# A change to a kernel

A Trainium2 kernel in raw Bass. Each change is traced through the code before it is run; then its result is given, and at the end why.

## The inputs

From the reference program:

~~~python
kernel_name = 'mk_gnn_resnorm_d2_gnn_r32_2c7373'
~~~

The reference program's inputs, by name, type and shape:

~~~text
x: float32 [3125, 256]
src: int32 [50000]
dst: int32 [50000]
edge_attr_3: float32 [50000, 3]
edge_weight: float32 [50000]
L0_gnn_Wn: float32 [3, 256, 256]
L0_gnn_bn: float32 [3, 256]
L0_gnn_Ws: float32 [3, 256, 256]
L0_gnn_bs: float32 [3, 256]
L1_gnn_W: float32 [256, 256]
L1_gnn_a_src: float32 [8, 32]
L1_gnn_a_dst: float32 [8, 32]
L1_gnn_edge_W: float32 [256, 3]
L1_gnn_edge_b: float32 [256]
L1_gnn_bias: float32 [256]
~~~

## The kernel

This version passes the check below. Parts that the changes do not touch are left out, as marked.

~~~python
from contextlib import ExitStack
import numpy as np
import concourse.bass as bass
from concourse import mybir
F32 = mybir.dt.float32
BF16 = mybir.dt.bfloat16
I32 = mybir.dt.int32
ALU = mybir.AluOpType
ACT = mybir.ActivationFunctionType
X = mybir.AxisListType.X
P = 128
SHIFT = 7
N = 3125
D = 256
E = 50000
HOPS = 3
HEADS = 8
HD = D // HEADS
EF = 3
NW = 26
HI = 32
USED = (N + P - 1) // P
EP = 125
EC = E // EP
U = 8
NC = 416
assert EP * EC == E and EC % U == 0 and NC % 16 == 0 and NC % U == 0 and NW % 2 == 0
assert NC >= (E + USED * (P - 1)) // P and NW * P >= N
REC = 8
HX = D + HEADS
NB = NC // 16
LAG = 2
BIG = 1.0e38
EPS = 1e-5
def build(nc, x, src, dst, edge_attr, edge_weight, Wn, bn, Ws, bs, W, a_src, a_dst, edge_W, edge_b, bias, out,
          debug=()):
    dbg = dict(debug)
    with ExitStack() as ctx:
        def sb(name, shape, dt=F32, where=ctx):
            return where.enter_context(nc.sbuf_tensor(name, shape, dt))
        def sem(name):
            return ctx.enter_context(nc.semaphore(name))
        def dram(name, shape):
            return nc.dram_tensor(name, shape, F32, kind="Internal").ap()
        rows_dram = [dram("rows_by_src", [P * NC, REC]), dram("rows_by_dst", [P * NC, REC])]
        h_dram = [dram("h_even", [NW * P, D]), dram("h_odd", [NW * P, D])]
# ... lines 47 to 50 left out
        identf = sb("identf", [P, P])
# ... lines 52 to 61 left out
        wT = sb("wT", [P, 2 * HOPS + 1, 2, D])
        bias6 = sb("bias6", [6, HOPS, D], BF16)
        ew36 = sb("ew36", [36, D], BF16)
        onesb = sb("onesb", [6, P], BF16)
# ... lines 66 to 74 left out
        TERMS = 2 * EP + P + 1
# ... lines 76 to 86 left out
        BW = HOPS * D
# ... lines 88 to 112 left out
        acc = sb("acc", [P, NW, HX])
        hcur = sb("hcur", [P, NW, D])
        x0 = sb("x0", [P, NW, HX])
        stg = sb("stg", [P, 2, 2 * D])
        stgT = sb("stgT", [P, 2, 2 * D])
        elu = sb("elu", [P, 2, 2 * D])
# ... lines 119 to 143 left out
        bank = [ctx.enter_context(nc.psum_tensor(f"bank{i}", [P, 512], F32)) for i in range(8)]
# ... lines 145 to 158 left out
        s_d = sem("vector_step")
# ... lines 160 to 178 left out
        s_x = sem("x_loaded")
# ... lines 180 to 184 left out
        s_x0z = sem("x_tail_cleared")
        s_clr = sem("acc_cleared")
        s_g = [sem(f"rows_gathered{i}") for i in range(U)]
        s_oneh = sem("onehot_made")
        s_mm = sem("chunk_summed")
        s_add = sem("chunk_added")
        s_stg = sem("window_staged")
        s_stT = sem("window_transposed")
        s_stTs = sem("window_transpose_stored")
        s_lin = sem("window_multiplied")
        s_ea = sem("elu_parts")
        s_em = sem("elu_min")
        s_new = sem("window_done")
        s_hst = sem("h_stored")
        s_ln = sem("layer_norm_step")
        s_sq = sem("layer_norm_root")
        s_ss = sem("s_gathered")
        s_eaT = sem("features_transposed")
# ... lines 203 to 220 left out
        s_dbg = sem("dbg")
        def nodes(t, cols=None):
            return t.rearrange("(w p) d -> p w d", p=P)
        def windows(engine, row, c, n):
            return nc.values_load_multi_w_load_instructions(
                row[0:1, bass.ds(c, n)], engines=(engine,), min_val=0, max_val=NW - 1,
                skip_runtime_bounds_check_because="a count of the USED windows, less one")[1]
        groups = EC // U
        def split(eng, parts, full, sem_, q):
            for i in range(3):
                nc.vector.tensor_copy(parts[i], full).then_inc(sem_, 1)
                eng.wait_ge(sem_, q + 2 * i + 1)
                if i < 2:
                    nc.vector.tensor_tensor(full, full, parts[i], ALU.subtract).then_inc(sem_, 1)
                    eng.wait_ge(sem_, q + 2 * i + 2)
        def turn(k):
            return k if k < HOPS else k + 1
        FULLW = N // P
        zero_tile = ohlo[:, 0:NC * REC * 2 // P, :].bitcast(F32).rearrange("p a b -> p (a b)")
        LN_STEPS = 6
        AL_ENDS = 6
        AL_CARRY = 17
        dotT = dot[:, :, :].rearrange("p (b c) h -> p b (c h)", b=NB)
        sdeT = sde[:, :, :].rearrange("p (b c) h -> p b (c h)", b=NB)
        brk3 = brk.rearrange("p (b e) -> p b e", b=NB)
        block = ctx.enter_context(nc.Block())
        @block.sync
        def _(sp):
# ... lines 249 to 266 left out
            for a in range(3):
                sp.dma_start(bias6[2 * a:2 * a + 2, :, :], b_parts[:, a, :, :]).then_inc(s_small, 16)
            sp.wait_ge(s_split, 11)
            for a in range(3):
# ... lines 271 to 282 left out
                sp.dma_start(recs[k][:, 0:NC, :], rows_dram[k].rearrange("(p c) k -> p c k", p=P)).then_inc(s_back, 16)
            sp.wait_ge(s_x0z, 2)
            for t in (x0, hcur):
                sp.dma_start(t[:, 0:FULLW, 0:D], x[0:FULLW * P, :].rearrange("(w p) d -> p w d", p=P)).then_inc(s_x, 16)
                sp.dma_start(t[0:N - FULLW * P, FULLW, 0:D], x[FULLW * P:N, :]).then_inc(s_x, 16)
            for k in range(HOPS - 1):
                sp.wait_ge(s_new, NW * (k + 1))
                sp.dma_start(nodes(h_dram[k]), hcur[:, :, :]).then_inc(s_hst, 16)
            sp.wait_ge(s_new, NW * (HOPS + 1))
            sp.dma_start(nodes(hh_dram), x0[:, :, 0:D]).then_inc(s_hst, 16)
            sp.wait_ge(s_ln, LN_STEPS + 2)
            sp.dma_start(nodes(ss_dram), s_src[:, :, :]).then_inc(s_hst, 16)
            sp.wait_ge(s_al, AL_ENDS)
            sp.dma_start(edge_dram, ends[:, :, :].rearrange("p b k -> p (b k)")).then_inc(s_end, 16)
            sp.wait_ge(s_end, 16)
# ... lines 298 to 302 left out
            for c in range(16):
                sp.dma_start(cin[c * HEADS:(c + 1) * HEADS, :, :].rearrange("p b k -> p (b k)"),
                             carry_dram[:, c * NB * 2:(c + 1) * NB * 2]).then_inc(s_end, 16)
            sp.wait_ge(s_ln, 2 * LN_STEPS + 6)
            sp.dma_start(out[0:FULLW * P, :].rearrange("(w p) d -> p w d", p=P), hcur[:, 0:FULLW, :]).then_inc(s_out, 16)
            sp.dma_start(out[FULLW * P:N, :], hcur[0:N - FULLW * P, FULLW, :]).then_inc(s_out, 16)
            sp.wait_ge(s_out, 32)
        @block.gpsimd
        def _(pool):
            pool.memset(identf[:, :], 0.0).then_inc(s_lane, 1)
            pool.memset(ones[:, :], 1.0).then_inc(s_lane, 1)
            pool.iota(iota_i[:, :], [[1, NC]], base=0, channel_multiplier=0).then_inc(s_lane, 1)
            pool.iota(lane_i[:, :], [[1, 1]], base=0, channel_multiplier=1).then_inc(s_lane, 1)
            pool.wait_ge(s_lane, 4)
            pool.affine_select(out=identf[:, :], in_=identf[:, :], compare_op=ALU.not_equal, fill=1.0, base=0,
                               pattern=[[-1, P]], channel_multiplier=1).then_inc(s_lane, 1)
            pool.affine_select(out=tri[:, :], in_=ones[:, :], compare_op=ALU.is_gt, fill=0.0, base=0,
                               pattern=[[-1, P]], channel_multiplier=1).then_inc(s_lane, 1)
            pool.affine_select(out=triu[:, :], in_=ones[:, :], compare_op=ALU.is_gt, fill=0.0, base=0,
                               pattern=[[1, P]], channel_multiplier=-1).then_inc(s_lane, 1)
            pool.wait_ge(s_fill, 1 + 32)
            pool.wait_ge(s_rec, 6)
            for k in range(2):
                with pool.Fori(0, groups // 2) as t:
                    for h in range(2):
                        g = 2 * t + h
                        pool.wait_ge(s_leave, g + groups * k + 1)
                        pool.wait_ge(s_pos, g + groups * k + 1)
                        pool.nop(nofuse=True)
                        for j in range(U):
                            pool.indirect_dma_start(
# ... lines 334 to 336 left out
                                in_offset=None).then_inc(s_scat[h], 16)
            def gather(p, t, table, ring, first):
                for j in range(U):
                    if ring is not None and not first:
                        pool.wait_ge(s_mm, ring * NC + (t - 1) * U + j + 1)
                        pool.nop(nofuse=True)
                    if j % 4 == 0:
                        pool.wait_ge(s_idx, p * (2 * NC // U + 2) + 2 * t + j // 4 + 1)
                        pool.nop(nofuse=True)
                    o = gath[:, j, :] if ring is not None else gath[:, j, 0:HEADS]
                    pool.indirect_dma_start(
                        out=o, out_offset=None, in_=table,
                        in_offset=bass.IndirectOffsetOnAxis(ap=idx[:, j:j + 1], axis=0)).then_inc(s_g[j], 16)
            for k in range(HOPS):
                if k >= 1:
                    pool.wait_ge(s_hst, 16 * k)
                gather(k, 0, x if k == 0 else h_dram[k - 1], k, k == 0)
                with pool.Fori(1, NC // U) as t:
                    gather(k, t, x if k == 0 else h_dram[k - 1], k, False)
            pool.wait_ge(s_hst, 16 * (HOPS + 1))
            pool.nop(nofuse=True)
            with pool.Fori(0, NC // U) as t:
                gather(HOPS, t, ss_dram, None, False)
            gather(HOPS + 1, 0, hh_dram, HOPS, False)
            with pool.Fori(1, NC // U) as t:
                gather(HOPS + 1, t, hh_dram, HOPS, False)
        @block.tensor
        def _(pe):
# ... lines 365 to 374 left out
            for k in range(2):
                def count(t, start, stop):
                    pe.wait_ge(s_oh, k * (groups + 1) + t + 2)
                    for j in range(0, U, 4):
                        i = pe.matmul(bank[0][:, :], ohhi[0:EP, bass.ds(t * U + j, 4), :].rearrange("p c k -> p (c k)"),
                                      ohlo[0:EP, bass.ds(t * U + j, 4), :].rearrange("p c k -> p (c k)"),
                                      start=start and j == 0, stop=stop and j == U - 4, skip_group_check=True)
                    return i
                pe.wait_ge(s_wT, 2 * HOPS + 1)
                count(0, True, False)
                with pe.Fori(1, groups - 1) as t:
                    count(t, False, False)
                count(groups - 1, False, True).then_inc(s_hist, 1)
                pe.wait_ge(s_part, 4 * k + 4)
                pe.matmul(bank[1][0:HI, 0:P], fold[:, :], blocks[:, :], start=True, stop=True).then_inc(s_sum, 1)
# ... lines 390 to 398 left out
                def spread(t, s, n, cold):
# ... lines 400 to 416 left out
                    yield
                def rank_step(t, first, last=False):
                    for s in range(2):
                        n = 2 * (groups * k + t) + s
                        pe.wait_ge(s_hiTs, n + 1)
                        if not first:
                            pe.wait_ge(s_rank, n - 1)
                        ahead = iter(()) if last and s else spread(t + s, 1 - s, n + 1, first and s == 0)
                        for half in range(2):
                            pe.wait_ge(s_tab, (EC // 2 + 1) * k + U // 2 * t + 2 * s + half + 1)
                            for j in (2 * half, 2 * half + 1):
                                pe.matmul(bank[7 * s][0:EP, j * P:(j + 1) * P], ohhiT[:, 4 * s + j, :],
                                          table[:, half, :], start=True, stop=True,
                                          skip_group_check=True).then_inc(s_look, 1)
                            for j in (2 * half, 2 * half + 1):
                                c = t * U + 4 * s + j
                                i = pe.matmul(bank[2][0:HI, 0:P],
                                              ohhi[0:EP, bass.ds(c, 1), :].rearrange("p c k -> p (c k)"),
                                              ohlo[0:EP, bass.ds(c, 1), :].rearrange("p c k -> p (c k)"),
                                              start=False, stop=False, skip_group_check=True)
                            i.then_inc(s_upd, 1)
                            next(ahead, None)
                for _ in spread(0, 0, 2 * groups * k, k == 0):
                    pass
                rank_step(0, k == 0)
                with pe.Fori(1, groups - 1) as t:
                    rank_step(t, False)
                rank_step(groups - 1, False, True)
            pe.wait_ge(s_rank, 4 * groups)
            def sum_chunks(k, t, first):
                for j in range(U):
                    n = k * NC + t * U + j
                    pe.wait_ge(s_g[j], 16 * (turn(k) * (NC // U) + t + 1))
                    pe.wait_ge(s_oneh, n + 1)
                    if not (first and j < 4):
                        pe.wait_ge(s_add, n - 3)
                    pe.matmul(bank[j % 4][:, 0:D], onehot[:, j % 4, :], gath[:, j, :], start=True,
                              stop=True).then_inc(s_mm, 1)
            def dense(k, t, first):
                parts = 4 if k < HOPS else 2
                for s in range(2):
                    n = k * NW + 2 * t + s
                    pe.wait_ge(s_stg, n + 1)
                    if not first:
                        pe.wait_ge(s_stTs, n - 1)
                    for q in range(parts):
                        i = pe.transpose(bank[4 + s][:, q * P:(q + 1) * P], stg[:, s, q * P:(q + 1) * P], identf[:, :])
                    i.then_inc(s_stT, 1)
                for s in range(2):
                    n = k * NW + 2 * t + s
                    pe.wait_ge(s_stTs, n + 1)
                    if not first:
                        pe.wait_ge(s_new, n - 1)
                    for q in range(parts):
                        i = pe.matmul(bank[6 + s][:, 0:D], stgT[:, s, q * P:(q + 1) * P],
                                      wT[:, 2 * k + q // 2, q % 2, :], start=q == 0, stop=k == HOPS and q == parts - 1)
                    if k < HOPS:
                        i = pe.matmul(bank[6 + s][:, 0:D], onesb[:, :], bias6[:, k, :], start=False, stop=True)
                    i.then_inc(s_lin, 1)
            pe.wait_ge(s_small, 16 * (2 * HOPS + 5 + 12))
            for k in range(HOPS):
                sum_chunks(k, 0, k == 0)
                with pe.Fori(1, NC // U) as t:
                    sum_chunks(k, t, False)
                dense(k, 0, k == 0)
                with pe.Fori(1, NW // 2) as t:
                    dense(k, t, False)
            dense(HOPS, 0, False)
            with pe.Fori(1, NW // 2) as t:
                dense(HOPS, t, False)
            def transpose_features(g, s):
                pe.wait_ge(s_fst, g + 1)
                pe.wait_ge(s_fsl, g + 1)
                pe.nop(nofuse=True)
                for j in range(4):
                    i = pe.transpose(bank[s][0:36, 0:2 * P].bitcast(BF16)[:, j * P:(j + 1) * P], fst[:, 4 * s + j, 0:36],
                                     identb[:, :])
                i.then_inc(s_eaT, 1)
            def score(t, first):
                ws = windows(mybir.EngineType.PE, win_next, t * U, U) if not first else (
                    (None, *windows(mybir.EngineType.PE, win_next, 1, U - 1)))
                for j in range(U):
                    n = t * U + j
                    if not (first and j < 2):
                        pe.wait_ge(s_oneh, HOPS * NC + n - 1)
                    pe.transpose(bank[2 + j % 2][:, 0:P // 2].bitcast(BF16), fst[:, j, 36:37].broadcast_to([P, P]),
                                 identb[:, :]).then_inc(s_lrow, 1)
                    if j % 4 == 0:
                        pe.wait_ge(s_eaTs, 2 * t + j // 4 + 1)
                    if not (first and j < 2):
                        pe.wait_ge(s_relu, n - 1)
                    pe.matmul(bank[4 + j % 2][:, 0:D], eaT[:, j // 4, (j % 4) * P:(j % 4 + 1) * P], ew36[:, :],
                              start=True, stop=True).then_inc(s_enc, 1)
                    if not (first and j == 0):
                        look_up(n - 1, (j - 1) % U, ws[j], first and 1 <= j < 3)
                    if j % 4 == 1:
                        transpose_features(2 * t + j // 4 + 1, 1 - j // 4)
            def look_up(n, j, w, cold):
                pe.wait_ge(s_oneh, HOPS * NC + n + 1)
                if not cold:
                    pe.wait_ge(s_em, (HOPS - 1) * NW + n - 1)
                    pe.wait_ge(s_sde, n - 1)
                for i in range(3):
                    mm = pe.matmul(bank[6 + j % 2][:, 0:HX], onehotb[:, j % 4, :],
                                   h_parts[i][:, bass.ds(w, 1), :].rearrange("p c k -> p (c k)"),
                                   start=i == 0, stop=i == 2)
                mm.then_inc(s_hd_, 1)
# ... lines 524 to 540 left out
            def attend(t):
                for j in range(U):
                    n = HOPS * NC + t * U + j
                    pe.wait_ge(s_val, t * U + j + 1)
                    pe.wait_ge(s_vx, t * U + j + 1)
                    pe.wait_ge(s_oneh, NC + n + 1)
                    pe.wait_ge(s_add, n - 3)
                    pe.matmul(bank[4 + j % 4][:, 0:HX], onehot[:, j % 4, :], val[:, j % 4, :], start=True,
                              stop=True).then_inc(s_mm, 1)
# ... lines 550 to 552 left out
        def _(act):
            for m in range(2 * HOPS + 1):
                act.wait_ge(s_wT_pe, m + 1)
                nc.scalar.copy(wT[:, m, :, :].rearrange("p a o -> p (a o)"), bank[m % 2][:, :]).then_inc(s_wT, 1)
            for k in range(2):
                act.wait_ge(s_seed, k + 1)
                nc.scalar.copy(table[:, 0, :], bank[2][0:HI, 0:P]).then_inc(s_tab, 1)
                def stage(c, j):
                    nc.scalar.copy(kst[0:EP, j:j + 4], key_f[0:EP, bass.ds(c, 4)]).then_inc(s_kst, 1)
                stage(0, 0)
                stage(4, 4)
                def store_hiT(g, s):
                    act.wait_ge(s_hiT, g + 1)
                    nc.scalar.copy(ohhiT[:, 4 * s:4 * s + 4, :],
                                   bank[3 + s][0:HI, 0:4 * EP].rearrange("p (a e) -> p a e", a=4)).then_inc(s_hiTs, 1)
                def step(t, last=False):
                    for j in range(U):
                        if j % 4 == 2:
                            act.wait_ge(s_eq, 5 * (2 * (groups * k + t) + j // 4) + 4)
                            act.nop(nofuse=True)
                            stage((t + 1) * U + j - 2, j - 2)
                        if j % 2:
                            act.wait_ge(s_upd, EC // 2 * k + U // 2 * t + j // 2 + 1)
                            nc.scalar.copy(table[:, (j // 2 + 1) % 2, :], bank[2][0:HI, 0:P]).then_inc(s_tab, 1)
                        if j % 4 == 1 and not (last and j == 5):
                            store_hiT(2 * (groups * k + t) + j // 4 + 1, 1 - j // 4)
                store_hiT(2 * groups * k, 0)
                step(0)
                with act.Fori(1, groups - 1) as t:
                    step(t)
                step(groups - 1, True)
            def dense(k, t):
                parts = 4 if k < HOPS else 2
                for s in range(2):
                    n = k * NW + 2 * t + s
                    act.wait_ge(s_stT, n + 1)
                    nc.scalar.copy(stgT[:, s, 0:parts * P], bank[4 + s][:, 0:parts * P]).then_inc(s_stTs, 1)
                if k < HOPS - 1:
                    for s in range(2):
                        n = k * NW + 2 * t + s
                        act.wait_ge(s_em, n + 1)
                        nc.scalar.activation(elu[:, s, 0:D], bank[6 + s][:, 0:D], ACT.Relu).then_inc(s_ea, 1)
                        nc.scalar.activation(elu[:, s, D:2 * D], elu[:, s, D:2 * D], ACT.Exp).then_inc(s_ea, 1)
            def stage_idx(p, t, h, first=False):
                if not (first and p == 0):
                    for j in range(4 * h, 4 * h + 4):
                        act.wait_ge(s_g[j], 16 * (p * (NC // U) + t))
                    act.nop(nofuse=True)
                if p == HOPS and not first:
                    nc.scalar.copy(s_sb[:, bass.ds((t - 1) * U + 4 * h, 4), :],
                                   gath[:, 4 * h:4 * h + 4, 0:HEADS]).then_inc(s_ss, 1)
                r, col = (recs[0], 1) if p < HOPS else (recs[1], 0)
                nc.scalar.copy(idx[:, 4 * h:4 * h + 4],
                               r[:, bass.ds(t * U + 4 * h, 4), col].bitcast(I32)).then_inc(s_idx, 1)
            act.wait_ge(s_back, 32)
            act.wait_ge(s_lo7, 2)
            for k in range(HOPS + 1):
                if k < HOPS:
                    stage_idx(k, 0, 0, True)
                    stage_idx(k, 0, 1, True)
                    with act.Fori(0, NC // U) as t:
                        stage_idx(k, t + 1, 0)
                        stage_idx(k, t + 1, 1)
                with act.Fori(0, NW // 2) as t:
                    dense(k, t)
                if k == HOPS - 1:
                    act.wait_ge(s_ln, 4)
                    nc.scalar.activation(stat[:, :, 2], stat[:, :, 1], ACT.Sqrt).then_inc(s_sq, 1)
            act.wait_ge(s_lo7, 3)
            def stage_recs(c, j):
                e = recs[1][:, bass.ds(c, 4), 2:8].bitcast(BF16)
                nc.scalar.copy(fst[:, j:j + 4, 36], lo_s[:, bass.ds(c, 4)]).then_inc(s_fsl, 1)
                for a in range(3):
                    i = nc.scalar.copy(fst[:, j:j + 4, 12 * a:12 * a + 12].rearrange("p c (b f) -> p c b f", b=3),
                                       e[:, :, 4 * a:4 * a + 4].unsqueeze(2).broadcast_to([P, 4, 3, 4]))
                i.then_inc(s_fst, 1)
# ... lines 629 to 632 left out
            def keep_s_dst(n, j):
                act.wait_ge(s_hd_, n + 1)
                act.nop(nofuse=True)
                nc.scalar.copy(sde[:, bass.ds(n, 1), :].rearrange("p c h -> p (c h)"),
                               bank[6 + j % 2][:, D:HX]).then_inc(s_sde, 1)
            def store_features(g, s):
                act.wait_ge(s_eaT, g + 1)
                nc.scalar.copy(eaT[:, s, :], bank[s][0:36, 0:2 * P].bitcast(BF16)).then_inc(s_eaTs, 1)
            def score(t):
                for j in range(U):
                    n = t * U + j
                    act.wait_ge(s_enc, n + 1)
                    if not (isinstance(t, int) and j < 4):
                        act.wait_ge(s_em, (HOPS - 1) * NW + n - 3)
                    nc.scalar.activation(encr[:, j % 4, :], bank[4 + j % 2][:, 0:D], ACT.Relu).then_inc(s_relu, 1)
                    if not (isinstance(t, int) and j == 0):
                        keep_s_dst(n - 1, (j - 1) % U)
                    if j % 4 == 2:
                        store_features(2 * t + j // 4 + 1, 1 - j // 4)
                    if j % 4 == 3:
                        stage_recs((t + 1) * U + j - 3, j - 3)
                        stage_idx(HOPS, t + 1, j // 4)
# ... lines 655 to 670 left out
            def attend(t):
                for j in range(U):
                    n = t * U + j
                    act.wait_ge(s_mm, HOPS * NC + n - 3)
                    act.nop(nofuse=True)
                    nc.scalar.copy(val[:, j % 4, D:HX], s_sb[:, bass.ds(n, 1), :].rearrange("p c h -> p (c h)")
                                   ).then_inc(s_vx, 1)
                    if j % 4 == 3:
                        stage_idx(HOPS + 1, t + 1, j // 4)
# ... lines 680 to 687 left out
        def _(dve):
# ... lines 689 to 829 left out
            def sum_chunks(k, t):
                row = win_late[0 if k < HOPS else 1]
                if isinstance(t, int):
                    ws = [None] * LAG + list(windows(mybir.EngineType.DVE, row, LAG, U - LAG))
                else:
                    ws = windows(mybir.EngineType.DVE, row, t * U, U)
                for j in range(U):
                    n = k * NC + t * U + j
                    c = t * U + j
                    cold = isinstance(t, int) and k == 0
                    m = n if k < HOPS else n + NC
                    if not (cold and j < 4):
                        dve.wait_ge(s_mm, n - 3)
                    if k < HOPS:
                        v.tensor_scalar(onehot[:, j % 4, :], iota_f[:, 0:P], lo_s[:, bass.ds(c, 1)],
                                        recs[0][:, bass.ds(c, 1), 2], ALU.is_equal, ALU.mult).then_inc(s_oneh, 1)
                    else:
                        v.tensor_scalar(onehot[:, j % 4, :], iota_f[:, 0:P], lo_s[:, bass.ds(c, 1)], None,
                                        ALU.is_equal).then_inc(s_oneh, 1)
                        dve.wait_ge(s_g[j], 16 * (turn(k) * (NC // U) + t + 1))
                        v.tensor_tensor(val[:, j % 4, 0:D].rearrange("p (h d) -> p h d", h=HEADS),
                                        gath[:, j, :].rearrange("p (h d) -> p h d", h=HEADS),
                                        s_sb[:, bass.ds(c, 1), :].rearrange("p c h -> p (c h)").unsqueeze(2)
                                        .broadcast_to([P, HEADS, HD]), ALU.mult).then_inc(s_val, 1)
                    if not (isinstance(t, int) and j < LAG):
                        add(k, n - LAG, (j - LAG) % U, ws[j])
            def add(k, n, j, w):
                wide = D if k < HOPS else HX
                b = bank[j % 4] if k < HOPS else bank[4 + j % 4]
                dve.wait_ge(s_mm, n + 1)
                dve.wait_ge(s_add, n) if not (isinstance(n, int) and n == 0) else None
                a = acc[:, bass.ds(w, 1), 0:wide].rearrange("p c d -> p (c d)")
                v.tensor_tensor(a, a, b[:, 0:wide], ALU.add).then_inc(s_add, 1)
            def dense(k, t, first):
                parts = 2 if k < HOPS else 1
                for s in range(2):
                    w = 2 * t + s
                    n = k * NW + w
                    if not first:
                        dve.wait_ge(s_stT, n - 1)
                    if k < HOPS:
                        v.tensor_copy(stg[:, s, 0:D], acc[:, bass.ds(w, 1), 0:D].rearrange("p c d -> p (c d)")
                                      ).then_inc(s_d, 1)
                        v.tensor_copy(stg[:, s, D:2 * D], hcur[:, bass.ds(w, 1), :].rearrange("p c d -> p (c d)")
                                      ).then_inc(s_stg, 1)
                    else:
                        v.tensor_copy(stg[:, s, 0:D], hcur[:, bass.ds(w, 1), :].rearrange("p c d -> p (c d)")
                                      ).then_inc(s_stg, 1)
                for s in range(2):
                    w = 2 * t + s
                    n = k * NW + w
                    h = hcur[:, bass.ds(w, 1), :].rearrange("p c d -> p (c d)")
                    y = bank[6 + s][:, 0:D]
                    xw = x0[:, bass.ds(w, 1), 0:D].rearrange("p c d -> p (c d)")
                    dve.wait_ge(s_lin, n + 1)
                    if k < HOPS - 1:
                        if not first:
                            dve.wait_ge(s_new, n - 1)
                        v.tensor_scalar(elu[:, s, D:2 * D], y, 0.0, None, ALU.min).then_inc(s_em, 1)
                    elif k == HOPS - 1:
                        v.tensor_tensor(h, xw, y, ALU.add).then_inc(s_new, 1)
                    else:
                        v.tensor_copy(xw, y).then_inc(s_new, 1)
                if k < HOPS - 1:
                    for s in range(2):
                        w = 2 * t + s
                        n = k * NW + w
                        dve.wait_ge(s_ea, 2 * n + 2)
                        v.scalar_tensor_tensor(out=hcur[:, bass.ds(w, 1), :].rearrange("p c d -> p (c d)"),
                                               in0=elu[:, s, D:2 * D], scalar=-1.0, in1=elu[:, s, 0:D],
                                               op0=ALU.add, op1=ALU.add).then_inc(s_new, 1)
            def layer_norm(q, r):
                sq = acc[:, :, 0:D]
                mean, var, root, inv = (stat[:, :, i] for i in range(4))
                v.tensor_reduce(mean, hcur[:, :, :], X, ALU.add).then_inc(s_ln, 1)
                dve.wait_ge(s_ln, q + 1)
                v.tensor_scalar(mean, mean, 1.0 / D, None, ALU.mult).then_inc(s_ln, 1)
                dve.wait_ge(s_ln, q + 2)
                mb = mean.unsqueeze(2).broadcast_to([P, NW, D])
                v.tensor_tensor(hcur[:, :, :], hcur[:, :, :], mb, ALU.subtract).then_inc(s_d, 1)
                dve.wait_ge(s_d, r + 1)
                v.tensor_tensor(sq, hcur[:, :, :], hcur[:, :, :], ALU.mult).then_inc(s_d, 1)
                dve.wait_ge(s_d, r + 2)
                v.tensor_reduce(var, sq, X, ALU.add).then_inc(s_ln, 1)
                dve.wait_ge(s_ln, q + 3)
                v.tensor_scalar(var, var, 1.0 / D, EPS, ALU.mult, ALU.add).then_inc(s_ln, 1)
                dve.wait_ge(s_sq, 1 if q == 0 else 2)
                v.reciprocal(inv, root).then_inc(s_ln, 1)
                dve.wait_ge(s_ln, q + 5)
                v.tensor_tensor(hcur[:, :, :], hcur[:, :, :], inv.unsqueeze(2).broadcast_to([P, NW, D]),
                                ALU.mult).then_inc(s_ln, 1)
                dve.wait_ge(s_ln, q + 6)
            dve.wait_ge(s_x, 64)
            for k in range(HOPS):
                v.memset(acc[:, :, :], 0.0).then_inc(s_clr, 1)
                dve.wait_ge(s_clr, k + 1)
                sum_chunks(k, 0)
                with dve.Fori(1, NC // U) as t:
                    sum_chunks(k, t)
                ws = windows(mybir.EngineType.DVE, win_late[0], NC, LAG)
                for n in range(LAG):
                    add(k, k * NC + NC - LAG + n, U - LAG + n, ws[n])
                dve.wait_ge(s_add, NC * (k + 1))
                if k:
                    dve.wait_ge(s_hst, 16 * k)
                dense(k, 0, k == 0)
                with dve.Fori(1, NW // 2) as t:
                    dense(k, t, False)
            dve.wait_ge(s_new, HOPS * NW)
            R = 3 * 2 * groups + HOPS * NW
            layer_norm(0, R)
            R += 2
            dense(HOPS, 0, False)
            with dve.Fori(1, NW // 2) as t:
                dense(HOPS, t, False)
            dve.wait_ge(s_new, (HOPS + 1) * NW)
            h4 = x0[:, :, 0:D]
            pr = acc[:, :, 0:D]
            for i, (a, o) in enumerate(((asrc_b, s_src[:, :, :]), (adst_b, x0[:, :, D:HX]))):
                for w in range(2):
                    half = slice(w * NW // 2, (w + 1) * NW // 2)
                    v.tensor_tensor(pr[:, half, :], h4[:, half, :],
                                    a[:, :].unsqueeze(1).broadcast_to([P, NW // 2, D]), ALU.mult).then_inc(s_d, 1)
                    R += 1
                    dve.wait_ge(s_d, R)
                    for ww in range(w * NW // 2, (w + 1) * NW // 2):
                        ins = v.tensor_reduce(o[:, ww, :], pr[:, ww, :].rearrange("p (h d) -> p h d", h=HEADS),
                                              X, ALU.add)
                    ins.then_inc(s_ln, 1)
                    dve.wait_ge(s_ln, LN_STEPS + 2 * i + w + 1)
            los(1)
            full = dot[:, 0:NC // 2, :].rearrange("p c (a f) -> p (c a) f", f=4)
            v.tensor_copy(full, recs[1][:, 0:NC, 3:7]).then_inc(s_split, 1)
            dve.wait_ge(s_split, 12)
            rb = recs[1][:, 0:NC, 2:8].bitcast(BF16)
            split(dve, [rb[:, :, 4 * i:4 * i + 4] for i in range(3)], full, s_split, 12)
            v.tensor_copy(lo_s[:, NC:NC + U], lo_s[:, NC - U:NC]).then_inc(s_lo7, 1)
            dve.wait_ge(s_lo7, 3)
            dve.wait_ge(s_hst, 16 * (HOPS + 1))
            split(dve, [h_parts[i][:, :, :] for i in range(3)], x0[:, :, :], s_split, 17)
            def score(t):
                for j in range(U):
                    n = t * U + j
                    cold = isinstance(t, int)
                    dve.wait_ge(s_lrow, n + 1)
                    if not (cold and j < 4):
                        dve.wait_ge(s_hd_, n - 3)
                    v.tensor_scalar(onehotb[:, j % 4, :], bank[2 + j % 2][:, 0:P // 2].bitcast(BF16), lane_f[:, 0:1], None,
                                    ALU.is_equal).then_inc(s_oneh, 1)
                    if not (cold and j < 2):
                        multiply(n - 2, (j - 2) % U)
                    if not (cold and j < 3):
                        take_dot(n - 3, (j - 3) % U)
            def multiply(n, j):
                dve.wait_ge(s_relu, n + 1)
                dve.wait_ge(s_sde, n + 1)
                v.tensor_tensor(prod[:, j % 4, :], encr[:, j % 4, :], bank[6 + j % 2][:, 0:D],
                                ALU.mult).then_inc(s_em, 1)
            def take_dot(n, j):
                dve.wait_ge(s_em, (HOPS - 1) * NW + n + 1)
                v.tensor_reduce(dot[:, bass.ds(n, 1), :].rearrange("p c h -> p (c h)"),
                                prod[:, j % 4, :].rearrange("p (h d) -> p h d", h=HEADS), X, ALU.add).then_inc(s_dot, 1)
# ... lines 992 to 1014 left out
            K = dotT
# ... lines 1016 to 1124 left out
_INS = ['x', 'src', 'dst', 'edge_attr_3', 'edge_weight', 'L0_gnn_Wn', 'L0_gnn_bn', 'L0_gnn_Ws', 'L0_gnn_bs',
        'L1_gnn_W', 'L1_gnn_a_src', 'L1_gnn_a_dst', 'L1_gnn_edge_W', 'L1_gnn_edge_b', 'L1_gnn_bias']
def kernel(**inputs):
# ... lines 1128 to 1131 left out
    for name in _INS:
        a = np.ascontiguousarray(inputs[name])
        arrays[f"in_{name}"] = a
        args.append(nc.dram_tensor(f"in_{name}", a.shape, mybir.dt.from_np(a.dtype), kind="ExternalInput").ap())
    out = nc.dram_tensor("out_0", (N, D), F32, kind="ExternalOutput").ap()
# ... lines 1137 to 1140 left out
~~~

## The check

Each version is built for the chip and then run in the instruction-level simulator with its race detector on. The run must end, and the outputs must be finite and agree with the reference within bounds. A version can fail by a data race, a semaphore race, a deadlock, NaN or inf, wrong values, a read of memory that it has not written, or a refusal by the build. The simulator fills memory that was never written with NaN and refuses most reads of bytes that still belong to an earlier tile.

## Change 1, to the kernel above

~~~diff
--- before.py
+++ after.py
@@ -188,12 +188,18 @@
         s_oneh = sem("onehot_made")
         s_mm = sem("chunk_summed")
         s_add = sem("chunk_added")
+        s_ostg = sem("own_staged")
+        s_oT = sem("own_transposed")
+        s_oTs = sem("own_transpose_stored")
+        s_oL = sem("own_multiplied")
+        s_own = sem("own_stored")
+        s_z = sem("window_summed")
         s_stg = sem("window_staged")
         s_stT = sem("window_transposed")
         s_stTs = sem("window_transpose_stored")
         s_lin = sem("window_multiplied")
         s_ea = sem("elu_parts")
-        s_em = sem("elu_min")
+        s_em = sem("elu_exp_less_1")
         s_new = sem("window_done")
         s_hst = sem("h_stored")
         s_ln = sem("layer_norm_step")
@@ -237,6 +243,7 @@
             return k if k < HOPS else k + 1
         FULLW = N // P
         zero_tile = ohlo[:, 0:NC * REC * 2 // P, :].bitcast(F32).rearrange("p a b -> p (a b)")
+        STORED = 16 * NW // 2
         LN_STEPS = 6
         AL_ENDS = 6
         AL_CARRY = 17
@@ -286,9 +293,11 @@
                 sp.dma_start(t[:, 0:FULLW, 0:D], x[0:FULLW * P, :].rearrange("(w p) d -> p w d", p=P)).then_inc(s_x, 16)
                 sp.dma_start(t[0:N - FULLW * P, FULLW, 0:D], x[FULLW * P:N, :]).then_inc(s_x, 16)
             for k in range(HOPS - 1):
-                sp.wait_ge(s_new, NW * (k + 1))
-                sp.dma_start(nodes(h_dram[k]), hcur[:, :, :]).then_inc(s_hst, 16)
-            sp.wait_ge(s_new, NW * (HOPS + 1))
+                with sp.Fori(0, NW // 2) as t:
+                    sp.wait_ge(s_new, NW * k + 2 * t + 2)
+                    sp.dma_start(nodes(h_dram[k])[:, bass.ds(2 * t, 2), :],
+                                 hcur[:, bass.ds(2 * t, 2), :]).then_inc(s_hst, 16)
+            sp.wait_ge(s_z, NW * (HOPS + 1))
             sp.dma_start(nodes(hh_dram), x0[:, :, 0:D]).then_inc(s_hst, 16)
             sp.wait_ge(s_ln, LN_STEPS + 2)
             sp.dma_start(nodes(ss_dram), s_src[:, :, :]).then_inc(s_hst, 16)
@@ -349,11 +358,11 @@
                         in_offset=bass.IndirectOffsetOnAxis(ap=idx[:, j:j + 1], axis=0)).then_inc(s_g[j], 16)
             for k in range(HOPS):
                 if k >= 1:
-                    pool.wait_ge(s_hst, 16 * k)
+                    pool.wait_ge(s_hst, STORED * k)
                 gather(k, 0, x if k == 0 else h_dram[k - 1], k, k == 0)
                 with pool.Fori(1, NC // U) as t:
                     gather(k, t, x if k == 0 else h_dram[k - 1], k, False)
-            pool.wait_ge(s_hst, 16 * (HOPS + 1))
+            pool.wait_ge(s_hst, STORED * (HOPS - 1) + 32)
             pool.nop(nofuse=True)
             with pool.Fori(0, NC // U) as t:
                 gather(HOPS, t, ss_dram, None, False)
@@ -443,8 +452,10 @@
                     rank_step(t, False)
                 rank_step(groups - 1, False, True)
             pe.wait_ge(s_rank, 4 * groups)
-            def sum_chunks(k, t, first):
+            def sum_chunks(k, t, first, side=None):
                 for j in range(U):
+                    if j == 4 and side is not None:
+                        side()
                     n = k * NC + t * U + j
                     pe.wait_ge(s_g[j], 16 * (turn(k) * (NC // U) + t + 1))
                     pe.wait_ge(s_oneh, n + 1)
@@ -452,38 +463,65 @@
                         pe.wait_ge(s_add, n - 3)
                     pe.matmul(bank[j % 4][:, 0:D], onehot[:, j % 4, :], gath[:, j, :], start=True,
                               stop=True).then_inc(s_mm, 1)
-            def dense(k, t, first):
-                parts = 4 if k < HOPS else 2
-                for s in range(2):
-                    n = k * NW + 2 * t + s
-                    pe.wait_ge(s_stg, n + 1)
-                    if not first:
-                        pe.wait_ge(s_stTs, n - 1)
-                    for q in range(parts):
-                        i = pe.transpose(bank[4 + s][:, q * P:(q + 1) * P], stg[:, s, q * P:(q + 1) * P], identf[:, :])
-                    i.then_inc(s_stT, 1)
-                for s in range(2):
-                    n = k * NW + 2 * t + s
-                    pe.wait_ge(s_stTs, n + 1)
-                    if not first:
-                        pe.wait_ge(s_new, n - 1)
-                    for q in range(parts):
-                        i = pe.matmul(bank[6 + s][:, 0:D], stgT[:, s, q * P:(q + 1) * P],
-                                      wT[:, 2 * k + q // 2, q % 2, :], start=q == 0, stop=k == HOPS and q == parts - 1)
-                    if k < HOPS:
-                        i = pe.matmul(bank[6 + s][:, 0:D], onesb[:, :], bias6[:, k, :], start=False, stop=True)
-                    i.then_inc(s_lin, 1)
+            def own_transpose(k, w, first):
+                pe.wait_ge(s_ostg, k * NW + w + 1)
+                if not first:
+                    pe.wait_ge(s_oTs, k * NW + w)
+                for q in range(2):
+                    i = pe.transpose(bank[4][:, q * P:(q + 1) * P], stg[:, 0, q * P:(q + 1) * P], identf[:, :])
+                i.then_inc(s_oT, 1)
+            def own_multiply(k, w, first):
+                pe.wait_ge(s_oTs, k * NW + w + 1)
+                if not first:
+                    pe.wait_ge(s_own, k * NW + w)
+                for q in range(2):
+                    pe.matmul(bank[6][:, 0:D], stgT[:, 0, q * P:(q + 1) * P], wT[:, 2 * k + 1, q, :],
+                              start=q == 0, stop=False)
+                pe.matmul(bank[6][:, 0:D], onesb[:, :], bias6[:, k, :], start=False, stop=True).then_inc(s_oL, 1)
+            def hop(k, w, first):
+                sum_chunks(k, 2 * w, first, lambda: own_transpose(k, w, first))
+                sum_chunks(k, 2 * w + 1, False, lambda: own_multiply(k, w, first))
+            def transpose(k, w, s, cold):
+                n = k * NW + w
+                pe.wait_ge(s_stg, n + 1)
+                if not cold:
+                    pe.wait_ge(s_stTs, n - 1)
+                for q in range(2):
+                    i = pe.transpose(bank[4 + s][:, q * P:(q + 1) * P], stg[:, s, q * P:(q + 1) * P], identf[:, :])
+                i.then_inc(s_stT, 1)
+            def multiply(k, w, s, cold):
+                n = k * NW + w
+                pe.wait_ge(s_stTs, n + 1)
+                if not cold:
+                    pe.wait_ge(s_z, n - 1)
+                for q in range(2):
+                    i = pe.matmul(bank[6 + s][:, 0:D], stgT[:, s, q * P:(q + 1) * P], wT[:, 2 * k, q, :],
+                                  start=q == 0, stop=q == 1)
+                i.then_inc(s_lin, 1)
+            def dense(k):
+                def pair(t, cold, last=False):
+                    transpose(k, 2 * t + 1, 1, cold)
+                    multiply(k, 2 * t, 0, cold)
+                    if not last:
+                        transpose(k, 2 * t + 2, 0, False)
+                    multiply(k, 2 * t + 1, 1, cold)
+                if k < HOPS:
+                    pe.wait_ge(s_own, (k + 1) * NW)
+                transpose(k, 0, 0, k == 0)
+                pair(0, k == 0)
+                with pe.Fori(1, NW // 2 - 1) as t:
+                    pair(t, False)
+                pair(NW // 2 - 1, False, True)
             pe.wait_ge(s_small, 16 * (2 * HOPS + 5 + 12))
             for k in range(HOPS):
-                sum_chunks(k, 0, k == 0)
-                with pe.Fori(1, NC // U) as t:
-                    sum_chunks(k, t, False)
-                dense(k, 0, k == 0)
-                with pe.Fori(1, NW // 2) as t:
-                    dense(k, t, False)
-            dense(HOPS, 0, False)
-            with pe.Fori(1, NW // 2) as t:
-                dense(HOPS, t, False)
+                if k:
+                    pe.wait_ge(s_stTs, k * NW)
+                    pe.wait_ge(s_z, k * NW)
+                hop(k, 0, k == 0)
+                with pe.Fori(1, NW) as w:
+                    hop(k, w, False)
+                dense(k)
+            dense(HOPS)
             def transpose_features(g, s):
                 pe.wait_ge(s_fst, g + 1)
                 pe.wait_ge(s_fsl, g + 1)
@@ -581,18 +619,52 @@
                 with act.Fori(1, groups - 1) as t:
                     step(t)
                 step(groups - 1, True)
-            def dense(k, t):
-                parts = 4 if k < HOPS else 2
-                for s in range(2):
-                    n = k * NW + 2 * t + s
-                    act.wait_ge(s_stT, n + 1)
-                    nc.scalar.copy(stgT[:, s, 0:parts * P], bank[4 + s][:, 0:parts * P]).then_inc(s_stTs, 1)
-                if k < HOPS - 1:
-                    for s in range(2):
-                        n = k * NW + 2 * t + s
-                        act.wait_ge(s_em, n + 1)
-                        nc.scalar.activation(elu[:, s, 0:D], bank[6 + s][:, 0:D], ACT.Relu).then_inc(s_ea, 1)
-                        nc.scalar.activation(elu[:, s, D:2 * D], elu[:, s, D:2 * D], ACT.Exp).then_inc(s_ea, 1)
+            def hop(k, w):
+                stage_idx(k, 2 * w + 1, 0)
+                act.wait_ge(s_oT, k * NW + w) if not (k == 0 and isinstance(w, int)) else None
+                act.nop(nofuse=True)
+                h = hcur[:, bass.ds(w, 1), :].rearrange("p c d -> p (c d)")
+                nc.scalar.copy(stg[:, 0, 0:D], h).then_inc(s_ostg, 1)
+                stage_idx(k, 2 * w + 1, 1)
+                act.wait_ge(s_oT, k * NW + w + 1)
+                nc.scalar.copy(stgT[:, 0, 0:D], bank[4][:, 0:D]).then_inc(s_oTs, 1)
+                stage_idx(k, 2 * w + 2, 0)
+                act.wait_ge(s_oL, k * NW + w + 1)
+                act.nop(nofuse=True)
+                nc.scalar.copy(h, bank[6][:, 0:D]).then_inc(s_own, 1)
+                stage_idx(k, 2 * w + 2, 1)
+            def stage(k, w, s, cold=False):
+                if not cold:
+                    act.wait_ge(s_stT, k * NW + w - 1)
+                    act.nop(nofuse=True)
+                nc.scalar.copy(stg[:, s, 0:D], (acc if k < HOPS else hcur)[:, bass.ds(w, 1), 0:D]
+                               .rearrange("p c d -> p (c d)")).then_inc(s_stg, 1)
+            def store_T(k, w, s, cold=False):
+                n = k * NW + w
+                act.wait_ge(s_stT, n + 1)
+                if not cold:
+                    act.wait_ge(s_lin, n - 1)
+                nc.scalar.copy(stgT[:, s, 0:D], bank[4 + s][:, 0:D]).then_inc(s_stTs, 1)
+            def dense(k):
+                def step(w, s, cold, more=2):
+                    if more > 0:
+                        store_T(k, w + 1, 1 - s, cold)
+                    if more > 1:
+                        stage(k, w + 2, s)
+                    if k < HOPS - 1:
+                        act.wait_ge(s_z, k * NW + w + 1)
+                        nc.scalar.activation(elu[:, s, D:2 * D], elu[:, s, 0:D], ACT.Exp).then_inc(s_ea, 1)
+                act.wait_ge(s_add, NC * (k + 1)) if k < HOPS else act.wait_ge(s_ln, LN_STEPS)
+                stage(k, 0, 0, k == 0)
+                stage(k, 1, 1, k == 0)
+                store_T(k, 0, 0, k == 0)
+                step(0, 0, k == 0)
+                step(1, 1, False)
+                with act.Fori(1, NW // 2 - 1) as t:
+                    step(2 * t, 0, False)
+                    step(2 * t + 1, 1, False)
+                step(NW - 2, 0, False, 1)
+                step(NW - 1, 1, False, 0)
             def stage_idx(p, t, h, first=False):
                 if not (first and p == 0):
                     for j in range(4 * h, 4 * h + 4):
@@ -610,11 +682,11 @@
                 if k < HOPS:
                     stage_idx(k, 0, 0, True)
                     stage_idx(k, 0, 1, True)
-                    with act.Fori(0, NC // U) as t:
-                        stage_idx(k, t + 1, 0)
-                        stage_idx(k, t + 1, 1)
-                with act.Fori(0, NW // 2) as t:
-                    dense(k, t)
+                    act.wait_ge(s_x, 64) if k == 0 else act.wait_ge(s_hst, STORED * k)
+                    hop(k, 0)
+                    with act.Fori(1, NW) as w:
+                        hop(k, w)
+                dense(k)
                 if k == HOPS - 1:
                     act.wait_ge(s_ln, 4)
                     nc.scalar.activation(stat[:, :, 2], stat[:, :, 1], ACT.Sqrt).then_inc(s_sq, 1)
@@ -860,44 +932,44 @@
                 dve.wait_ge(s_add, n) if not (isinstance(n, int) and n == 0) else None
                 a = acc[:, bass.ds(w, 1), 0:wide].rearrange("p c d -> p (c d)")
                 v.tensor_tensor(a, a, b[:, 0:wide], ALU.add).then_inc(s_add, 1)
-            def dense(k, t, first):
-                parts = 2 if k < HOPS else 1
-                for s in range(2):
-                    w = 2 * t + s
+            def dense(k):
+                def at(t, w):
+                    return t[:, bass.ds(w, 1), 0:D].rearrange("p c d -> p (c d)")
+                def total(w, s, cold):
                     n = k * NW + w
-                    if not first:
-                        dve.wait_ge(s_stT, n - 1)
-                    if k < HOPS:
-                        v.tensor_copy(stg[:, s, 0:D], acc[:, bass.ds(w, 1), 0:D].rearrange("p c d -> p (c d)")
-                                      ).then_inc(s_d, 1)
-                        v.tensor_copy(stg[:, s, D:2 * D], hcur[:, bass.ds(w, 1), :].rearrange("p c d -> p (c d)")
-                                      ).then_inc(s_stg, 1)
-                    else:
-                        v.tensor_copy(stg[:, s, 0:D], hcur[:, bass.ds(w, 1), :].rearrange("p c d -> p (c d)")
-                                      ).then_inc(s_stg, 1)
-                for s in range(2):
-                    w = 2 * t + s
+                    dve.wait_ge(s_lin, n + 1)
+                    if k == HOPS:
+                        v.tensor_copy(at(x0, w), bank[6 + s][:, 0:D]).then_inc(s_z, 1)
+                        return
+                    if not cold:
+                        dve.wait_ge(s_new, n - 1)
+                    v.tensor_tensor(elu[:, s, 0:D], bank[6 + s][:, 0:D], at(hcur, w), ALU.add).then_inc(s_z, 1)
+                def finish(w, s):
                     n = k * NW + w
-                    h = hcur[:, bass.ds(w, 1), :].rearrange("p c d -> p (c d)")
-                    y = bank[6 + s][:, 0:D]
-                    xw = x0[:, bass.ds(w, 1), 0:D].rearrange("p c d -> p (c d)")
-                    dve.wait_ge(s_lin, n + 1)
-                    if k < HOPS - 1:
-                        if not first:
-                            dve.wait_ge(s_new, n - 1)
-                        v.tensor_scalar(elu[:, s, D:2 * D], y, 0.0, None, ALU.min).then_inc(s_em, 1)
-                    elif k == HOPS - 1:
-                        v.tensor_tensor(h, xw, y, ALU.add).then_inc(s_new, 1)
-                    else:
-                        v.tensor_copy(xw, y).then_inc(s_new, 1)
-                if k < HOPS - 1:
-                    for s in range(2):
-                        w = 2 * t + s
-                        n = k * NW + w
-                        dve.wait_ge(s_ea, 2 * n + 2)
-                        v.scalar_tensor_tensor(out=hcur[:, bass.ds(w, 1), :].rearrange("p c d -> p (c d)"),
-                                               in0=elu[:, s, D:2 * D], scalar=-1.0, in1=elu[:, s, 0:D],
-                                               op0=ALU.add, op1=ALU.add).then_inc(s_new, 1)
+                    if k == HOPS - 1:
+                        dve.wait_ge(s_z, n + 1)
+                        v.tensor_tensor(at(hcur, w), elu[:, s, 0:D], at(x0, w), ALU.add).then_inc(s_new, 1)
+                        return
+                    dve.wait_ge(s_ea, n + 1)
+                    v.tensor_scalar(elu[:, s, D:2 * D], elu[:, s, D:2 * D], 1.0, -1.0, ALU.min, ALU.add).then_inc(s_em, 1)
+                    dve.wait_ge(s_em, n + 1)
+                    v.scalar_tensor_tensor(out=at(hcur, w), in0=elu[:, s, 0:D], scalar=0.0, in1=elu[:, s, D:2 * D],
+                                           op0=ALU.max, op1=ALU.add).then_inc(s_new, 1)
+                if k == HOPS:
+                    with dve.Fori(0, NW // 2) as t:
+                        total(2 * t, 0, False)
+                        total(2 * t + 1, 1, False)
+                    return
+                dve.wait_ge(s_own, (k + 1) * NW)
+                total(0, 0, k == 0)
+                total(1, 1, k == 0)
+                finish(0, 0)
+                with dve.Fori(1, NW // 2) as t:
+                    total(2 * t, 0, False)
+                    finish(2 * t - 1, 1)
+                    total(2 * t + 1, 1, False)
+                    finish(2 * t, 0)
+                finish(NW - 1, 1)
             def layer_norm(q, r):
                 sq = acc[:, :, 0:D]
                 mean, var, root, inv = (stat[:, :, i] for i in range(4))
@@ -921,6 +993,8 @@
                 dve.wait_ge(s_ln, q + 6)
             dve.wait_ge(s_x, 64)
             for k in range(HOPS):
+                if k:
+                    dve.wait_ge(s_stg, NW * k)
                 v.memset(acc[:, :, :], 0.0).then_inc(s_clr, 1)
                 dve.wait_ge(s_clr, k + 1)
                 sum_chunks(k, 0)
@@ -930,19 +1004,13 @@
                 for n in range(LAG):
                     add(k, k * NC + NC - LAG + n, U - LAG + n, ws[n])
                 dve.wait_ge(s_add, NC * (k + 1))
-                if k:
-                    dve.wait_ge(s_hst, 16 * k)
-                dense(k, 0, k == 0)
-                with dve.Fori(1, NW // 2) as t:
-                    dense(k, t, False)
+                dense(k)
             dve.wait_ge(s_new, HOPS * NW)
-            R = 3 * 2 * groups + HOPS * NW
+            R = 3 * 2 * groups
             layer_norm(0, R)
             R += 2
-            dense(HOPS, 0, False)
-            with dve.Fori(1, NW // 2) as t:
-                dense(HOPS, t, False)
-            dve.wait_ge(s_new, (HOPS + 1) * NW)
+            dense(HOPS)
+            dve.wait_ge(s_z, (HOPS + 1) * NW)
             h4 = x0[:, :, 0:D]
             pr = acc[:, :, 0:D]
             for i, (a, o) in enumerate(((asrc_b, s_src[:, :, :]), (adst_b, x0[:, :, D:HX]))):
@@ -965,7 +1033,7 @@
             split(dve, [rb[:, :, 4 * i:4 * i + 4] for i in range(3)], full, s_split, 12)
             v.tensor_copy(lo_s[:, NC:NC + U], lo_s[:, NC - U:NC]).then_inc(s_lo7, 1)
             dve.wait_ge(s_lo7, 3)
-            dve.wait_ge(s_hst, 16 * (HOPS + 1))
+            dve.wait_ge(s_hst, STORED * (HOPS - 1) + 16)
             split(dve, [h_parts[i][:, :, :] for i in range(3)], x0[:, :, :], s_split, 17)
             def score(t):
                 for j in range(U):
~~~

### Trace

1. The diff, in order.
 - New semaphores `s_ostg, s_oT, s_oTs, s_oL, s_own, s_z`, and `STORED = 16 * NW // 2` = 208.
 - sync: each h store becomes 13 two-window DMAs on `s_hst`; the `hh_dram` store now waits on `s_z`.
 - gpsimd: `s_hst` thresholds become 208k and 448.
 - PE: own-term transpose and multiply (banks 4, 6) inside the hop, then a pipelined `dense` (banks 4 to 7).
 - ACT: `hop`, `stage`, `store_T`, and Exp on `elu`.
 - DVE: `total`/`finish`, a wait before clearing `acc`, `R` less HOPS*NW, and the wait before `split` of `x0` set to `STORED * (HOPS - 1) + 16`.

2. Counts. NW=26, NC=416, U=8, so NC//U = 52 = 2*26, and `hop(k, w)` covers chunks groups 2w and 2w+1. `stage_idx` runs two firsts, then t=1..52 in halves, which gives 106 increments a pass and matches `p * (2 * NC // U + 2)`. `s_em` gets one per window for k=0,1, so 52 = `(HOPS-1)*NW`, as `score` expects. The `s_d` increments of the old staging are gone, and so are HOPS*NW of `R`. `s_new` ends at 78 and `s_z` at 104, which agree with their waits.

3. Does the hop deadlock? PE in group 2w does j=0..3, then needs `s_ostg` ≥ 26k+w+1. ACT reaches that copy after `stage_idx(k, 2w+1, 0)`, which needs gathers 0..3 of group 2w. Those need only matmuls of group 2w-1 and indices already staged. ACT then needs gathers 4..7 of group 2w, with the same dependence, and `s_oT`, which PE posts at j==4. `stage_idx(k, 2w+2, 0)` needs gathers 0..3 of group 2w+1, hence matmuls 0..3 of group 2w, already issued. `s_oL` comes at j==4 of group 2w+1. At w=0 and w=25 the same order holds; the last staging is t=52, the padded one as before. No cycle.

4. Hop hazards. `stg[:,0]` is rewritten after `s_oT` ≥ 26k+w, so the preceding transpose has read it. `stgT[:,0]` is rewritten after ACT has passed the preceding `s_oL`. Bank 4 is protected by `pe.wait_ge(s_oTs, k * NW + w)` and bank 6 by `s_own`. For k≥1, PE waits for `s_stTs` and `s_z` at 26k before reusing banks 4 and 6. The three matmuls of bank 6 are consecutive, so one start flag serves them. `hcur` is read by ACT after `s_x` 64 (k=0) or `s_hst` 208k, which follows every `s_new` of the preceding hop. That same wait keeps ACT's own-term overwrite behind the h store, replacing the removed DVE `s_hst` wait; DVE itself follows through `s_own`.

5. `dense` order. ACT stages 0 and 1, stores 0; step(0) stores 1, stages 2, then waits `s_z` 26k+1. PE does transpose 0, 1, multiply 0, transpose 2, multiply 1. Transpose 2 needs stage 2, issued before ACT blocks. DVE's total(1) needs multiply 1, which therefore comes. At t=6, total(12) waits `s_new` 26k+11, meaning finish(10), issued in the trip before; total(13) waits 26k+12, meaning finish(11), just before it. At the tail, step(24) stores 25, and finish(25) closes the hop. No cycle here either.

6. `dense` hazards. `stgT[:,s]` is overwritten after `s_lin` ≥ n-1, so window n-2 was multiplied; at k=3, w=0, n=78 the value is 77, which covers index 76 in slot 0. `elu[:,s,0:D]` is overwritten after finish(n-2). Bank 6+s is rewritten after `s_z` ≥ n-1. `acc` is cleared after `s_stg` 26k, when ACT has copied every window. For k=3 ACT stages `hcur` after `s_ln` 6, the last layer-norm step.

7. Arithmetic. ELU becomes max(y,0) + (min(exp y,1) - 1), the same function. Could Exp overflow? That needs y above about 88; nothing printed bounds y, but ordinary GNN magnitudes after two hops lie well below. The last hop adds `x0` without ELU, as before. ACT and DVE reading PSUM with fp32 is legal by the Trainium skill's PSUM page.

8. `s_hst` waits for the h stores. Value 208 is met only when all 13 stores of hop 0 have fully landed, since hop 1's stores need `s_new` ≥ 28, behind ACT's wait on 208. Likewise 416. The pool's 448 = 416+16+16 is the full sum. Those three admit one set of increments only.

9. Can DVE's 432 be met by something other than the hh store? Sync issues
 `sp.dma_start(nodes(hh_dram), x0[:, :, 0:D]).then_inc(s_hst, 16)`, then
 `sp.wait_ge(s_ln, LN_STEPS + 2)`, then
 `sp.dma_start(nodes(ss_dram), s_src[:, :, :]).then_inc(s_hst, 16)`.
 The wait between them is on DVE's reduction progress, 8, not on the hh store. Both DMAs can be in flight, each adding up to 16 from 416. DVE waits `s_hst` ≥ 432, which 16 from hh, 16 from ss, or a mixture such as 9+7 satisfies. The Trainium skill's DMA page ("Why a DMA increments its semaphore by 16") describes exactly this: two DMAs in flight on one semaphore let an intermediate threshold pass before the first has landed, and completion is not FIFO per issuing engine.

10. Does anything else put hh's completion before DVE goes on? Printed DVE lines between the ss trigger and the wait are the second attention vector's reductions, copies, `split` of the record features and waits on `s_ln`, `s_d`, `s_split`, `s_lo7`. None follows the hh store. The pool's 448 wait is full, but DVE's printed lines do not wait on a gather there. `los` is partly left out, so nothing is claimed from it. The old wait was 16*(HOPS+1) = 64, the full sum of four stores; the new one is one store short.

11. Consequence. `split(dve, ..., x0[:, :, :], s_split, 17)` subtracts in place on `x0`, while the hh store may still be reading `x0[:, :, 0:D]`. So the ambiguous wait guards a real overwrite, and a data race stands behind it.

12. Weighing. Hop, dense, bank and buffer ordering close. The one open place is DVE's 432 with two stores outstanding on `s_hst`: the wait itself is ambiguous on the printed lines whatever the timing, and comes before the overwrite. The forecast is a semaphore race, with a data race on `x0` as the next likeliest report; a pass would require the two stores to be treated as ordered.

Verdict before the run: it fails with a semaphore race (chance of passing: 24 in 100).

### Result

The version failed with a semaphore race.

~~~text
SemaphoreRace: DVE (I-6989) waits for semaphore $167 h_stored >= 432, which can be met by SP (I-154) (incremented it to 432) and also by SP (I-156) (incremented it to 448): on hardware the wait may pass after either.
~~~

## Trying a fix

Step 9 found this fault. DVE's wait for `h_stored` >= 432 is `dve.wait_ge(s_hst, STORED * (HOPS - 1) + 16)`; SP's increments to 432 and 448 belong to the `hh_dram` and `ss_dram` stores. The repair must await both, at the full 448.

~~~diff
--- before.py
+++ after.py
@@ -1034,5 +1034,5 @@
             v.tensor_copy(lo_s[:, NC:NC + U], lo_s[:, NC - U:NC]).then_inc(s_lo7, 1)
             dve.wait_ge(s_lo7, 3)
-            dve.wait_ge(s_hst, STORED * (HOPS - 1) + 16)
+            dve.wait_ge(s_hst, STORED * (HOPS - 1) + 32)
             split(dve, [h_parts[i][:, :, :] for i in range(3)], x0[:, :, :], s_split, 17)
             def score(t):
~~~

The sum 2 * 208 + 16 + 16 = 448 needs every store, so no subset can meet the wait, and `x0` is split only after the `hh_dram` store has landed. No deadlock follows: the `ss_dram` store needs `s_ln` at 8, and DVE has already brought it to 10. The other printed `s_hst` waits are at full sums. The remaining risk is a later fault that the stopped run hid. Chance of passing: 88 in 100.

The patched version passed the check.

The run confirms that at 448 neither the semaphore race nor a hidden fault shows; the patched version was not run on a chip. The patch cures the fault. It gives up only the start of the `x0` split while the `ss_dram` store is in flight, which the kernel before the change did not have either. Awaiting both stores is not the only repair, though the attempt said that it must: a semaphore of its own for the `hh_dram` store would keep that overlap; no run tested this.

## Why change 1 failed

On a semaphore that only DMAs raise, a wait for at least a count is ambiguous when an increment that it does not count is ordered neither after the wait nor after the increments that it does count. The Trainium skill's DMA page supports this for two DMAs in flight on one semaphore. Before the change, `16 * (HOPS + 1)` = 64 took the full sum of four stores.

The result on a chip could be wrong. After the wait, `split` subtracts in place on `x0`, which the `hh_dram` store may still be reading, so later gathers could fetch altered rows. Not run.

The trace in hindsight. The forecast was right. Steps 9 and 10 decided it, and both hold: the first found no completion order in the `s_ln` wait between the two stores, and the second found no other ordering in the printed DVE lines.

Recounted: 208, 416, 432 and 448, the old 64, 106 index stagings a pass, 78 for `s_new` and 104 for `s_z` all hold.

Step 10 set aside `los`, whose body is not printed; the message settles that nothing there orders the wait. The overflow question in step 7 rested on a guess about magnitudes; the patched version keeps that arithmetic.

To carry over. When a change rewrites thresholds on a semaphore shared by several DMAs, list every DMA that can be in flight at each wait. A threshold below their full sum is safe only if the increments that it leaves out are ordered after the wait, or after the increments that it counts.
